# Per-image dynamic convolution followed by focused linear attention over a batch

A Trainium2 kernel in raw Bass, and a series of changes to it. Each change is traced through the code, then its result is given.

The kernel runs five engine programs side by side, and every cross-engine order is an explicit semaphore wait against an exact count. The sync engine streams planes, pixels, tap tables and residuals into SBUF and stores `x1` and `out`; TensorE convolves, projects and transposes into PSUM, VectorE, ScalarE and GpSimd prepare operands, and VectorE and ScalarE empty the banks. Group statistics come from `bn_stats` records in `ST`, which `bn_aggr` joins in `deviations`. Images are software-pipelined: while image b is in attention, image b+1 has its attention input prepared, image b+2 is convolved and image b+3 has its pixel statistics taken. Single tiles and two-slot buffers are recycled by counts that start with a credit, such as `Y_CR` on `y_rdy`.

## The inputs

The reference program's inputs, by name, type and shape:

~~~text
x: float32 [16, 256, 64, 64]
L0_conv_base_kernel: float32 [8, 32, 32, 3, 3]
L0_conv_ap_w1: float32 [64, 256]
L0_conv_ap_b1: float32 [64]
L0_conv_ap_w2: float32 [8, 64]
L0_conv_ap_b2: float32 [8]
L0_conv_meta_w1: float32 [64, 256]
L0_conv_meta_b1: float32 [64]
L0_conv_meta_w2: float32 [256, 64]
L0_conv_meta_b2: float32 [256]
L1_conv_Wq: float32 [256, 256]
L1_conv_bq: float32 [256]
L1_conv_Wkv: float32 [512, 256]
L1_conv_bkv: float32 [512]
L1_conv_Wproj: float32 [256, 256]
L1_conv_bproj: float32 [256]
L1_conv_dwc_w: float32 [32, 1, 5, 5]
L1_conv_dwc_b: float32 [32]
L1_conv_scale_param: float32 [1, 1, 256]
~~~

## The kernel

This version passes the check below. Parts that the changes do not touch are left out, as marked.

~~~python
import concourse.bass as bass
from concourse import mybir
from contextlib import ExitStack
def conv_then_focused_attention(
    nc: bass.Bass,
    xp: bass.AP,
    xr: bass.AP,
    conv_w: bass.AP,
    mlp_w1: bass.AP,
    mlp_b1: bass.AP,
    mlp_w2: bass.AP,
    mlp_b2: bass.AP,
    wqkv: bass.AP,
    bqkv: bass.AP,
    head_scale: bass.AP,
    wproj: bass.AP,
    bproj: bass.AP,
    bproj_patch: bass.AP,
    toeplitz: bass.AP,
    dw_taps: bass.AP,
    dw_b: bass.AP,
    mats: bass.AP,
# ... lines 23 to 25 left out
):
    f32, f16 = mybir.dt.float32, mybir.dt.float16
    ALU = mybir.AluOpType
    ACT = mybir.ActivationFunctionType
    AX = mybir.AxisListType
    RMAX = bass.bass_isa.ReduceOp.max
    B, C, N = out.shape[0], out.shape[1], out.shape[2] * out.shape[3]
    P = 128
    HALVES = C // P
    UNIT = 512
    NU = N // UNIT
    TPU = UNIT // P
    NT = N // P
    HD = 32
    HEADS = C // HD
    HPH = HEADS // HALVES
    TAPS = 9
    GROUPS = 8
    GPH = GROUPS // HALVES
    PW = 34
    PLANE = 33 * PW
    PIX = N // 4
    PAIRS = 2 * NU
    XS = 64.0
    GN_EPS = 1e-5
    FOCUS_EPS = 1e-6
    TINY = 1e-30
    KVC = P + HPH
    QUARTER_PI = 0.7853981633974483
    HALF_PI = 1.5707963267948966
    ctx = ExitStack()
    with ctx:
        def sb(name, shape, dt=f32):
            return ctx.enter_context(nc.sbuf_tensor(name, shape, dt))
        def pb(name):
            return ctx.enter_context(nc.psum_tensor(name, [P, 512], f32))
        def sem(name):
            return ctx.enter_context(nc.semaphore(name))
        x1 = nc.dram_tensor("x1", (B, C, 4, PIX), f32).ap()
        XHL = sb("XHL", [P, 2, HALVES, N], f16)
        V = sb("V", [P, HD, 2, NT * HEADS], f16)
        FM = V[:, :, :, :].rearrange("p c a n -> p (c a n)").bitcast(f32).rearrange("p (c n) -> p c n", c=HD)
        TP = sb("TP", [P, HD, 3, 2, P], f16)
        WQ = sb("WQ", [P, 2, HALVES, 3 * C], f16)
        BQ = sb("BQ", [P, 3 * C], f16)
        ONES = sb("ONES", [P, P], f16)
        WP = sb("WP", [P, 2, HALVES, C], f16)
        FL = sb("FL", [P, C])
        BD = sb("BD", [P, GPH, 2 * HALVES, 2, 4 * 2 * HD], f16)
        NOT = sb("NOT", [32, P + 2], f16)
        KB = sb("KB", [P, HALVES, TAPS, HD])
        W1 = sb("W1", [P, HALVES, P])
        W2 = sb("W2", [P, C])
        MATS = sb("MATS", [P, 3, P])
        ID, GM, SAME = (MATS[:, i, :] for i in range(3))
        MASK = sb("MASK", [P, GPH])
        KVS = sb("KVS", [P, HALVES, KVC])
        COEF = sb("COEF", [P, TAPS, HALVES * TAPS])
        K23 = sb("K23", [P, 2, 2, 512])
        K2, K3 = K23[:, 0], K23[:, 1]
        VT = sb("VT", [P, 2, 2, HALVES, P + 2])
        QT = VT[:, :, :, :, :].rearrange("p a b c d -> p (a b c d)")[:, 0:1024].rearrange(
            "p (a h n) -> p a h n", a=2, h=HALVES)
        PL = sb("PL", [P, PLANE])
        SL = sb("SL", [P, 2, 2, PLANE], f16)
        VF = V[:, :, :, :].rearrange("p c a n -> p (c a n)").bitcast(f32)
# ... lines 92 to 94 left out
        U = U2[:, :, :].rearrange("p s (h m y x) -> p s h m y x", h=HALVES, m=4, y=4)
        UF = U2[:, :, :].rearrange("p s (h n) -> p s h n", h=HALVES)
        RX = sb("RX", [P, HALVES * TAPS * HD + 4 * HALVES * 2 * 3 * 2 * HD // 2])
        X2 = RX[:, 0:2 * PIX].rearrange("p (s n) -> p s n", s=2)
        ROT = RX[:, 0:HALVES * TAPS * HD].rearrange("p (h t o) -> p h t o", h=HALVES, t=TAPS)
        RHL = RX[:, HALVES * TAPS * HD:].bitcast(f16).rearrange(
            "p (v a h s y n) -> p v a h s y n", v=2, a=2, h=HALVES, s=2, y=3)
        RTMP = RX[:, HALVES * TAPS * HD:2 * HALVES * TAPS * HD].rearrange("p (h t o) -> p h t o", h=HALVES, t=TAPS)
        XR = sb("XR", [P, 4, PIX])
        O = XR[:, 0, :].rearrange("p (a n) -> p a n", a=2)
        OT = XR[:, 1, :].bitcast(f16).rearrange("p (a h n) -> p a h n", a=2, h=HALVES)
        R = XR[:, 2:4, :].rearrange("p s (h m n) -> p s h m n", h=HALVES, m=4)
        B1 = sb("B1", [P, 1])
        B2 = sb("B2", [P, 2, HALVES])
        BP = sb("BP", [P, HALVES])
        BPC = sb("BPC", [P, GROUPS])
        DWB = sb("DWB", [P, HD])
        CK = sb("CK", [P, 2])
        GRID = sb("GRID", [P, 2, 2, HALVES, TAPS])
        XX, XY = GRID[:, 0], GRID[:, 1]
        ST = sb("ST", [P, 2, GROUPS, 2, 6])
        MV = sb("MV", [P, 2, GROUPS, 2])
        GS = sb("GS", [P, 7, 2 * GROUPS])
        MEAN, DEV, SPREAD, VAR, ROOT, STD, RSTD = (GS[:, i, :] for i in range(7))
        SB = sb("SB", [P, 2, 3, GROUPS])
        PR0 = sb("PR0", [P, 2, GROUPS])
        POOLED = sb("POOLED", [P, HALVES])
        MODM = sb("MODM", [P, HALVES, GPH])
        MODC = sb("MODC", [P, GROUPS])
        PR = sb("PR", [P, 3, HALVES])
        SC1, BI1, BSC = (PR[:, i, :] for i in range(3))
        HID = sb("HID", [P, 3])
        ZB = sb("ZB", [P, 4, HALVES])
        SIN = sb("SIN", [P, 3, HALVES])
        TT = sb("TT", [P, 2, HALVES, TAPS])
        TU = sb("TU", [P, 2, HALVES, TAPS])
        TW = sb("TW", [P, 3, 2, HALVES * TAPS])
        S2 = sb("S2", [P, TPU])
        S6 = sb("S6", [P, TPU])
        RATIO = sb("RATIO", [P, 2, TPU])
        NORM = sb("NORM", [P, TPU])
        Z = sb("Z", [P, 2, HEADS])
        SCAL = sb("SCAL", [P, 24])
        def col(i):
            return SCAL[:, i:i + 1]
# ... lines 140 to 142 left out
        F = [pb("F0"), pb("F1")]
        VAB = ctx.enter_context(nc.psum_tensor("VAB", [P, 2, 512], f32))
        VA = [VAB[:, 0, :], VAB[:, 1, :]]
        T = [pb("T0"), pb("T1")]
        PP = pb("PP")
        DW = [F[0], F[1], VA[0], VA[1]]
        SM = pb("SM")
# ... lines 150 to 203 left out
        VLO_CR, FM_CR, O_CR, OL_CR, Y_CR = 2, 4, 2, 2, 2
        AT_CR, OUT_CR, QT_CR, Z_CR = 1, 1, 1, 4
        N_W, N_C = 8, 8
        Y_OUT = 16 * HALVES
        X1_IN = 16 * 4
        X2_CR = X1_IN
        N_CHAIN, N_UNIT = 26, 5
        N_ROT = 27
        N_WR = 14
        block = ctx.enter_context(nc.Block())
        TF = XHL[:, :, :, :].rearrange("p a h n -> p (a h n)").bitcast(f32)
# ... lines 215 to 219 left out
        W_A, W_B, W_C, W_D, W_E, W_F = (TF[:, 4096 + 256 * i:4352 + 256 * i] for i in range(6))
# ... lines 221 to 223 left out
        CHUNKS = HD * 3 * P // PIX
        TPM = TP[:, :, :, :, :].rearrange("p c k a n -> p (c k) a n")
        KS = K23[:, :, :, :].rearrange("p k a n -> p k (a n)")
        def taps_tile(i):
            return U2[:, i % 2, :] if i % 4 < 2 else KS[:, i % 2, :]
        def alive(u):
            return lambda d: 0 <= 2 * u + d < PAIRS
        def carry(eng):
            eng.sem_inc(carried, 1)
        IN_SLOT = (3, 3, 2)
        def early(c):
            return isinstance(c, int) and c < 2
        def plane_tile(c, g):
# ... lines 237 to 239 left out
        def pixel_tile(c, g):
            return XR[:, g % 4, :] if early(c) else X2[:, g % 2, :]
# ... lines 242 to 272 left out
        def _(sp):
# ... lines 274 to 278 left out
            def load_planes(c, g):
                if early(c):
                    sp.dma_start(PL0[:, g % 3, :], xp[c, g, :, :]).then_inc(xp_in[g % 3], 16)
                else:
                    sp.dma_start(PL[:, :], xp[bass.ds(c, 1), g, :, :].rearrange("b p n -> (b p) n")
                                 ).then_inc(pl_in, 16)
            def load_pixels(c, g):
                s = xr_in[g % 4] if early(c) else x2_in[g % 2]
                sp.dma_start(pixel_tile(c, g), xr[bass.ds(c, 1), g, :, :].rearrange("b p n -> (b p) n")
                             ).then_inc(s, 16)
            def load_stats(c, g):
                sp.dma_start(stats_tile(c, g), xr[bass.ds(c, 1), g, :, :].rearrange("b p n -> (b p) n")
                             ).then_inc(stats_sem(c, g)[0], 16)
            def load_taps(i):
                if i >= 4:
                    sp.wait_ge(tp_dve, i - 3)
                    carry(sp)
                sp.dma_start(taps_tile(i), toeplitz[:, i * PIX:(i + 1) * PIX]).then_inc(taps_in[i % 4], 16)
# ... lines 297 to 301 left out
            def next_unit(c, u):
                sp.wait_ge(l_rdy, 2 * NU * c + HALVES * (u - 1))
                carry(sp)
                load_unit(c, u)
            def load_residual(b, u):
                sp.wait_ge(y_out[u % 2], Y_OUT * (b * NU // 2 + u // 2 + OUT_CR))
                carry(sp)
                for h in range(HALVES):
                    sp.dma_start(R[:, u % 2, h, :, :],
                                 x1u[bass.ds(b, 1), :, h, :, P * u:P * (u + 1)].rearrange("b p m n -> (b p) m n")
                                 ).then_inc(r_in[u % 2], 16)
            def store_x1(c, g):
                sp.wait_ge(shifted, GROUPS * c + g + 1)
                carry(sp)
                s = x1_out[g % 4] if early(c) else x2_out[g % 2]
                for m in range(4):
                    sp.dma_start(x1[bass.ds(c, 1), HD * g:HD * (g + 1), m, :].rearrange("b c n -> (b c) n"),
                                 pixel_tile(c, g)[HD * m:HD * (m + 1), :]).then_inc(s, 16)
            def store(b, u, h):
                sp.wait_ge(y_rdy, (b * NU + u) * HALVES + h + 1 + Y_CR)
                carry(sp)
                sp.dma_start(ov[bass.ds(b, 1), :, h, :, P * u:P * (u + 1)].rearrange("b p m n -> (b p) m n"),
                             R[:, u % 2, h, :, :]).then_inc(y_out[u % 2], 16)
            def weights(c):
                sp.wait_ge(wr_rdy, N_WR * (c + 1))
                carry(sp)
                if not early(c) or c:
                    sp.wait_ge(conv_full, 2 * GROUPS * c)
                    carry(sp)
                for j in range(GPH // 2 if early(c) else GPH):
                    weight_block(sp, j)
            def planes_after(c, g, before):
                sp.wait_ge(cl_rdy, before)
                carry(sp)
                load_planes(c, g)
            def pixels_after(c, g):
                if early(c):
                    sp.wait_ge(x1_out[g % 4], X1_IN * (2 * c + g // 4))
                else:
                    sp.wait_ge(x2_out[g % 2], X2_CR + X1_IN * (4 * (c - 2) + g // 2))
                carry(sp)
                load_pixels(c, g)
            def first_convolution():
                for g in range(3):
                    planes_after(0, g + 3, g + 1)
                for g in range(GROUPS):
                    if g < 4:
                        load_taps(2 * g + 4)
                        load_taps(2 * g + 5)
                    store_x1(0, g)
                    if g + 6 < GROUPS:
                        planes_after(0, g + 6, g + 4)
                    if 1 <= g <= 4:
                        pixels_after(0, g + 3)
                    if g == 3:
                        for k in range(3):
                            planes_after(1, k, GROUPS - (k == 0))
                weights(1)
                for g in range(4):
                    pixels_after(1, g)
            def second_convolution():
                for g in range(3):
# ... lines 364 to 377 left out
                for g in range(GROUPS):
                    store_x1(1, g)
                    if g + 6 < GROUPS:
                        planes_after(1, g + 6, GROUPS + g + 4)
                    if g < 2:
                        for k in (4 + 2 * g, 5 + 2 * g):
                            sp.wait_ge(s0_rdy, 2 * (2 * GROUPS + k - 4) + 2)
                            carry(sp)
                            load_stats(2, k)
                    if 1 <= g <= 4:
                        pixels_after(1, g + 3)
                    if 3 <= g <= 5:
                        for u in (2 * g - 4, 2 * g - 3):
                            next_unit(0, u)
                for s in range(4):
                    sp.wait_ge(x1_out[s], X1_IN * 4)
                    carry(sp)
            def step(b, u, p, s1, s2):
                if p == 0:
                    if s2 and 2 <= u < GROUPS:
                        pixels_after(b + 2, u)
                    if 3 <= u <= NU:
                        load_residual(b, u - 1)
                else:
                    if 2 <= u < NU + 2:
                        store(b, u - 2, 0)
                        store(b, u - 2, 1)
                    if s1 and 3 <= u <= NU:
                        next_unit(b + 1, u - 1)
                    if s2 and 1 <= u <= GROUPS:
                        store_x1(b + 2, u - 1)
                    if s2 and u + 2 < GROUPS:
                        planes_after(b + 2, u + 2, GROUPS * (b + 2) + u + 2)
            def batch(b, ahead):
                s1, s2, s3 = ahead >= 1, ahead >= 2, ahead >= 3
                if s2:
                    planes_after(b + 2, 0, GROUPS * (b + 2))
                for s in range(2):
                    sp.wait_ge(y_out[s], Y_OUT * (b * NU // 2 + OUT_CR))
                    carry(sp)
                if s3:
                    for g in range(4):
                        load_stats(b + 3, g)
                if s1:
# ... lines 422 to 426 left out
                    for u in range(2):
                        load_unit(b + 1, u)
                if s2:
                    weights(b + 2)
                if s3:
                    for g in range(4, GROUPS):
                        sp.wait_ge(s0_rdy, 2 * (GROUPS * (b + 3) + g - 4) + 2)
                        carry(sp)
                        load_stats(b + 3, g)
                if s2:
                    sp.wait_ge(wt_in, 256 * (b + 3))
                    carry(sp)
                    for g in range(2):
                        load_pixels(b + 2, g)
                    planes_after(b + 2, 1, GROUPS * (b + 2) + 1)
                if s3:
                    sp.wait_ge(s0_rdy, 2 * GROUPS * (b + 4))
                    carry(sp)
                for u in range(2):
# ... lines 446 to 469 left out
            for g in range(4):
                sp.wait_ge(s0_rdy, 2 * g + 2)
                carry(sp)
                load_stats(1, g)
            sp.wait_ge(s0_rdy, 12)
            carry(sp)
            for i in range(4):
                load_taps(i)
            for g in range(4, GROUPS):
                sp.wait_ge(s0_rdy, 2 * (GROUPS + g - 4) + 2)
                carry(sp)
                load_stats(1, g)
            weights(0)
            for g in range(4):
                sp.wait_ge(s0_rdy, 2 * (GROUPS + g + 4) + 2)
                carry(sp)
                load_pixels(0, g)
# ... lines 487 to 496 left out
        def _(pool):
# ... lines 498 to 575 left out
            def batch(b, ahead):
                s1, s2 = ahead >= 1, ahead >= 2
                if s2:
                    rotation(b + 2)
                    conv_low(b + 2, 0)
                pool.wait_ge(fm_rdy, HD * (b + 1) + FM_CR)
                for u in range(NU + 1):
                    for p in range(2):
                        if u:
                            add_depthwise(b, u - 1, p)
                        if s1 and u >= 3:
                            attn_input(b + 1, u - 3, p)
                        if s2 and p == 1 and u + 1 < GROUPS:
                            conv_low(b + 2, u + 1)
                if s1:
                    pool.wait_ge(attn_full, (b + 1) * NT + AT_CR)
                    carry(pool)
                    ones()
                    for u in (NU + 1, NU + 2):
                        for p in range(2):
                            attn_input(b + 1, u - 3, p)
# ... lines 597 to 602 left out
            for g in range(3):
                conv_low(0, g)
            rotation(1, lambda j: conv_low(0, 3 + j // 2) if j in (0, 2, 4, 6) else None)
            conv_low(0, 7)
            for g in range(3):
# ... lines 608 to 620 left out
        def _(dve):
            v = nc.vector
            steps = [0, 0, 0]
            SET, LINK, UNIT_LINK = 0, 1, 2
            def setup(ins):
                steps[SET] += 1
                ins.then_inc(set_chain, 1)
                dve.wait_ge(set_chain, steps[SET])
            for t in (ONES, BQ, KVS, HID, NOT, ST):
                setup(v.memset(t[:], XS if t is ONES else 1.0 if t is ST else 0.0))
            setup(v.memset(CK[:, :], HALF_PI))
            for s, n in ((x1_rdy, X1_CR), (f_max, MAX_CR), (f_cube, CUBE_CR), (v_lo, VLO_CR), (o_rdy, O_CR),
                         (ol_rdy, OL_CR), (cube_used, USED_CR), (z_rdy, Z_CR),
                         (y_rdy, Y_CR), (attn_full, AT_CR), (qt_rdy, QT_CR)):
                dve.sem_inc(s, n)
            def over(dst, src, top):
# ... lines 637 to 644 left out
            def scaled_kernels():
                dve.wait_ge(set_pool, 2)
                over(a_r, m_k, 4096.0)
                setup(v.tensor_scalar(conv_fac, a_r, XS, None, ALU.mult))
                setup(v.reciprocal(conv_fac, conv_fac))
                setup(v.tensor_scalar(KB[:, :, :, :], KB[:, :, :, :], a_r, None, ALU.mult))
                dve.sem_inc(kb_rdy, 1)
# ... lines 652 to 689 left out
            def scales():
                setup(v.tensor_tensor(m_w, m_w, m_b, ALU.max))
                over(a_w, m_w, 16384.0)
                setup(v.tensor_scalar(inv_a, a_w, XS, None, ALU.mult))
                setup(v.tensor_scalar(den_eps, inv_a, FOCUS_EPS, None, ALU.mult))
                setup(v.tensor_tensor(den_eps, den_eps, den_eps, ALU.mult))
                setup(v.reciprocal(inv_a, inv_a))
                setup(v.tensor_tensor(inv_a2, inv_a, inv_a, ALU.mult))
                setup(v.tensor_scalar(v_bound, m_v, 16600.0, m_bv, ALU.mult, ALU.add))
                over(a_v, v_bound, 32768.0)
                setup(v.tensor_tensor(v_fac, inv_a, a_v, ALU.mult))
                setup(v.tensor_tensor(fm_fac, a_v, a_t, ALU.mult))
                setup(v.reciprocal(fm_fac, fm_fac))
                setup(v.tensor_scalar(spare, s_t, 1.0, None, ALU.add))
                setup(v.tensor_scalar(spare, spare, v_bound, m_db, ALU.mult, ALU.add))
                over(a_o, spare, 32768.0)
                over(a_p, m_p, 16384.0)
                setup(v.tensor_tensor(out_fac, a_o, a_p, ALU.mult))
                setup(v.reciprocal(out_fac, out_fac))
                setup(v.tensor_scalar(spare, a_w, XS * FOCUS_EPS, None, ALU.mult))
                setup(v.tensor_scalar(FL[:, :], W_B, spare, None, ALU.mult))
                dve.sem_inc(ready, 1)
# ... lines 712 to 715 left out
            def split_bias():
                split(bq32, bh16, bl16, a_w)
                setup(v.tensor_copy(BQ[0:1, :], bh16[0:1, :]))
                setup(v.tensor_copy(BQ[32:33, :], bl16[32:33, :]))
# ... lines 720 to 724 left out
            def link(k, ins):
                steps[LINK] += 1
                ins.then_inc(chain, 1)
                dve.wait_ge(chain, k * N_CHAIN + steps[LINK])
            def both(row):
                return row.rearrange("p (l g) -> p l g", l=2)
            def deviations(k, pixels, results):
                steps[LINK] = 0
                dve.wait_ge(s0_rdy, pixels)
                carry(dve)
                if not early(k):
                    dve.wait_ge(s1_rdy, results)
                    carry(dve)
                for layer in range(2):
                    for g in range(GROUPS):
                        ins = v.bn_aggr(MV[:, layer, g, :], ST[:, layer, g, :, :].rearrange("p q s -> p (q s)"))
                        if (layer, g) != (1, GROUPS - 1):
                            steps[LINK] += 1
                            ins.then_inc(chain, 1)
                link(k, ins)
                v.tensor_copy(both(DEV), MV[:, :, :, 0]).then_inc(mean_rdy, 1)
            def spreads(k):
                dve.wait_ge(mean_mm, k + 1)
                link(k, v.tensor_copy(MEAN, SM[:, 0:16]))
                link(k, v.tensor_tensor(DEV, DEV, MEAN, ALU.subtract))
                link(k, v.tensor_tensor(SPREAD, DEV, DEV, ALU.mult))
                v.tensor_tensor(both(SPREAD), both(SPREAD), MV[:, :, :, 1], ALU.add).then_inc(spread_rdy, 1)
            def variance(k):
                dve.wait_ge(spread_mm, k + 1)
                v.tensor_scalar(VAR, SM[:, 16:32], GN_EPS, None, ALU.add).then_inc(var_rdy, 1)
            def deviation_out(k, c):
# ... lines 756 to 760 left out
                link(k, v.reciprocal(RSTD, STD))
                if c is not None:
                    v.tensor_tensor(SB[:, 0, 2, :], DEV[:, 0:8], RSTD[:, 0:8], ALU.mult).then_inc(patch_rdy, 1)
            def scale_and_bias(k):
                sc, bi = (SB[:, :, i, :] for i in range(2))
                link(k, v.tensor_scalar(sc, both(RSTD), XS, None, ALU.mult))
                link(k, v.scalar_tensor_tensor(bi, both(MEAN), -1.0, sc, ALU.mult, ALU.mult))
                assert steps[LINK] == N_CHAIN, steps
            def unit_norms(c):
                steps[UNIT_LINK] = 0
                def unit_link(ins, wait=True):
                    steps[UNIT_LINK] += 1
                    ins.then_inc(unit_chain, 1)
                    if wait:
                        dve.wait_ge(unit_chain, c * N_UNIT + steps[UNIT_LINK])
                for j in range(GPH):
                    r = slice(32 * j, 32 * j + 32)
                    unit_link(v.tensor_copy(PR[r, 0:2, :], SB[r, 1, 0:2, :].rearrange(
                        "p i (h g) -> p i h g", h=HALVES)[:, :, :, j]), j == GPH - 1)
                unit_link(v.tensor_tensor(BSC, BP[:, :], SC1, ALU.mult))
                v.tensor_tensor(BI1, BI1, BSC, ALU.subtract).then_inc(norm_rdy[1], 1)
                assert steps[UNIT_LINK] == N_UNIT, steps
# ... lines 783 to 803 left out
            def modulation_back(c):
                dve.wait_ge(mod_mm, c + 1)
                v.tensor_copy(MODC[:, :], SM[:, 56:64]).then_inc(modc_rdy, 1)
            def take_norms(c):
                v.tensor_copy(PR0[:, :, :], SB[:, 0, 0:2, :]).then_inc(norm_rdy[0], 1)
            def pixel_stats(c, g):
                s, n = stats_sem(c, g)
                dve.wait_ge(s, n)
                carry(dve)
                for q in range(2):
                    v.bn_stats(ST[:, 0, g, q, :], stats_tile(c, g)[:, UNIT * q:UNIT * (q + 1)]).then_inc(s0_rdy, 1)
            def high(c, g):
                dve.wait_ge(cx_main, GROUPS * c + g + 1)
                rows = plane_tile(c, g).rearrange("p (r c) -> p r c", c=PW)
                for p in range(2):
                    v.memset(rows[64 * p:64 * p + 64, 32 * p, :], 0.0).then_inc(cx_rdy, 1)
                for p in range(4):
                    v.memset(rows[32 * p:32 * p + 32, 1 - p // 2:33 - p // 2, 32 * (p % 2)], 0.0).then_inc(cx_rdy, 1)
                slots = 3 if early(c) else 2
                if g >= slots:
                    dve.wait_ge(conv_full, 2 * (GROUPS * c + g - slots) + 2)
                dve.wait_ge(cx_rdy, 6 * (GROUPS * c + g + 1))
                v.tensor_copy(half_tile(c, g)[:, 0, :], plane_tile(c, g)).then_inc(ch_rdy, 1)
            def conv_out(c, k):
                g, q = divmod(k, 2)
                if k == 0:
                    dve.wait_ge(modc_rdy, c + 1)
                wait_pixels(dve, c, g)
                dve.wait_ge(conv_full, 2 * GROUPS * c + k + 1)
                tile = pixel_tile(c, g)[:, UNIT * q:UNIT * (q + 1)]
                v.scalar_tensor_tensor(tile, conv_bank(c, q)[:, :], MODC[:, g:g + 1], tile, ALU.mult, ALU.add
                                       ).then_inc(x1_rdy, 1)
            def result_stats(c, k):
                g, q = divmod(k, 2)
                dve.wait_ge(x1_rdy, 2 * GROUPS * c + k + 1 + X1_CR)
                v.bn_stats(ST[:, 1, g, q, :], pixel_tile(c, g)[:, UNIT * q:UNIT * (q + 1)]).then_inc(s1_rdy, 1)
            def attn_input(c, u, h, first):
                if not first:
# ... lines 842 to 914 left out
            def finish(b, u, h):
                dve.wait_ge(y_full, (b * NU + u) * HALVES + h + 1)
                dve.wait_ge(r_in[u % 2], Y_OUT * (b * NU // 2 + u // 2 + 1))
                r = R[:, u % 2, h, :, :].rearrange("p m n -> p (m n)")
                v.scalar_tensor_tensor(r, PP[:, :], out_fac, r, ALU.mult, ALU.add).then_inc(y_rdy, 1)
            def low_out(b, u, p):
                m = b * PAIRS + 2 * u + p
                dve.wait_ge(oh_rdy, m + 1)
                hi, lo = (OT[:, i, :, 2 * P * p:2 * P * (p + 1)] for i in range(2))
                v.scalar_tensor_tensor(lo, T[1][:, :].rearrange("p (h n) -> p h n", h=HALVES), a_o, hi, ALU.mult,
                                       ALU.subtract).then_inc(ol_rdy, 1)
            def step_q(b, u, p, live, nxt, keys=False, conv=False):
                n = b * 2 * PAIRS + PAIRS + 2 * u + p
                k = 2 * u + p - 1
# ... lines 929 to 950 left out
                if live(p) or keys:
                    cube(n, p)
                if p == 0 and live(-4):
                    finish(b, u - 2, 0)
                if keys and p == 1:
                    scale_k(n - 1, 0)
            def tail(k, c):
                deviation_out(k, c)
                channel_means(c)
                scale_and_bias(k)
                hidden(c)
                heads(c)
            def batch(b, ahead):
                s1, s2, s3 = ahead >= 1, ahead >= 2, ahead >= 3
                low_v(b, 0, 0)
                with dve.Fori(1, 5) as u:
                    for p in range(2):
                        step_kv(b, u, p)
                for u in range(5, NU):
                    for p in range(2):
                        step_kv(b, u, p)
                        if s2 and 2 * u + p == 11:
                            modulation(b + 2)
                        if s2 and 2 * u + p == 13:
                            modulation_back(b + 2)
                n = b * 2 * PAIRS + PAIRS - 1
                ratio(n, 1, S2, S6)
                scale_k(n, 1)
                low_v(b, NU - 1, 1)
                if s3:
                    pixel_stats(b + 3, 0)
                state(b)
                if s3:
                    for g in range(1, GROUPS):
                        pixel_stats(b + 3, g)
                if s2:
                    high(b + 2, 0)
                k = b + 4
                if s1:
                    deviations(k, 2 * GROUPS * (b + 4 if s3 else B), 2 * GROUPS * (b + 2))
                    spreads(k)
                    variance(k)
                if s3:
                    tail(k, b + 3)
                elif s1:
                    deviation_out(k, None)
                    scale_and_bias(k)
                if s1:
                    unit_norms(b + 1)
                for u in range(NU + 3):
                    for p in range(2):
                        step_q(b, u, p, alive(u), s1 and u >= 3, s1 and u == NU, s2)
                if s3:
                    take_norms(b + 3)
            dve.wait_ge(w_in, 16 * N_W)
            softplus()
            largest_weights()
            dve.wait_ge(c_in, 16 * N_C)
            largest_kernel()
            for g in range(GROUPS):
                pixel_stats(0, g)
            scaled_kernels()
            deviations(0, 2 * GROUPS, 0)
            spreads(0)
            variance(0)
            tail(0, 0)
            take_norms(0)
            modulation(0)
            modulation_back(0)
            for g in range(3):
                high(0, g)
            largest_biases()
            scales()
            for g in range(GROUPS):
                pixel_stats(1, g)
            deviations(1, 4 * GROUPS, 0)
            spreads(1)
            variance(1)
            tail(1, 1)
            for h in range(HALVES):
                split(wq32[:, h, :], WQ[:, 0, h, :], WQ[:, 1, h, :], a_w)
            for i in range(4):
                low_taps(i)
            for g in range(GROUPS):
                for q in range(2):
                    conv_out(0, 2 * g + q)
                    if q == 0 and g + 3 < GROUPS:
                        high(0, g + 3)
                    result_stats(0, 2 * g + q)
                    if q == 1 and g + 4 == GROUPS:
                        take_norms(1)
                    if q == 1 and g == 0:
                        split_bias()
                    if q == 1 and g == 1:
                        split(wp32, WP[:, 0], WP[:, 1], a_p)
                    if 2 <= g < 6:
                        low_taps(2 * g + q)
            dve.sem_inc(ready, 1)
            modulation(1)
            for g in range(3):
                high(1, g)
            modulation_back(1)
            deviations(2, 4 * GROUPS, 2 * GROUPS)
            for g in range(GROUPS):
                for q in range(2):
                    conv_out(1, 2 * g + q)
                    if q == 0 and g + 3 < GROUPS:
                        high(1, g + 3)
                    result_stats(1, 2 * g + q)
# ... lines 1060 to 1068 left out
                    variance(2)
                if g == 2:
                    deviation_out(2, None)
                    scale_and_bias(2)
                    unit_norms(0)
                if g == 3:
                    deviations(3, 6 * GROUPS, 3 * GROUPS)
                if g == 4:
                    spreads(3)
                if g == 5:
                    variance(3)
                if g == 6:
                    deviation_out(3, 2)
# ... lines 1082 to 1097 left out
        def _(act):
# ... lines 1099 to 1111 left out
            def squash(c):
                if not (early(c) and c == 0):
                    act.wait_ge(rot_chain, N_ROT * (c - 1) + 2)
                act.wait_ge(zb_rdy, c + 1)
# ... lines 1116 to 1186 left out
            def high_out(b, u, p):
                act.wait_ge(ot_full, b * PAIRS + 2 * u + p + 1)
                a.activation(OT[:, 0, :, 2 * P * p:2 * P * (p + 1)],
                             T[1][:, :].rearrange("p (h n) -> p h n", h=HALVES), ACT.Copy, scale=a_o
                             ).then_inc(oh_rdy, 1)
            def step_q(b, u, p, live, nxt, keys=False, conv=False):
                n = b * 2 * PAIRS + PAIRS + 2 * u + p
                if nxt:
                    attn_input(b + 1, u - 3, p)
                if live(p - 3):
                    high_out(b, u - 2 + p, 1 - p)
                if live(p) or keys:
                    squares(n, p)
                if live(p - 1):
                    norms(n - 1, 1 - p, den_eps)
                    transposed_q(b, u - 1 + p, 1 - p)
                elif keys:
                    norms(n - 1, 1 - p, inv_a2)
                if live(p) or keys:
                    sixths(n, p)
                if conv and p == 0 and u + 1 < GROUPS:
                    planes(b + 2, u + 1)
                if conv and p == 1 and 1 <= u <= GROUPS:
                    shift(b + 2, u - 1)
            def shift(c, g):
                act.wait_ge(s1_rdy, 2 * (GROUPS * c + g) + 2)
                tile = pixel_tile(c, g)
                a.activation(tile, tile, ACT.Identity, bias=BPC[:, g:g + 1]).then_inc(shifted, 1)
            def batch(b, ahead):
                s1, s2 = ahead >= 1, ahead >= 2
                for p in range(2):
                    copy_v(b, 0, p)
                with act.Fori(1, NU) as u:
                    for p in range(2):
                        step_kv(b, u, p)
                norms(b * 2 * PAIRS + PAIRS - 1, 1, inv_a2)
                depthwise(b, ahead)
                if s1:
                    act.wait_ge(norm_rdy[1], b + 2)
                for u in range(NU + 3):
                    for p in range(2):
                        step_q(b, u, p, alive(u), s1 and u >= 3, s1 and u == NU, s2)
# ... lines 1229 to 1286 left out
        def _(pe):
            t_ = nc.tensor
            def group_mean(k):
                pe.wait_ge(mean_rdy, k + 1)
                t_.matmul(SM[:, 0:16], GM, DEV, start=True, stop=True).then_inc(mean_mm, 1)
            def group_spread(k):
                pe.wait_ge(spread_rdy, k + 1)
                t_.matmul(SM[:, 16:32], GM, SPREAD, start=True, stop=True).then_inc(spread_mm, 1)
            def patch_mean(c):
                pe.wait_ge(patch_rdy, c + 1)
                t_.matmul(SM[:, 32:40], SAME, SB[:, 0, 2, :], start=True, stop=True).then_inc(patch_mm, 1)
            def hidden(c):
                pe.wait_ge(pooled_rdy, GPH * (c + 1))
# ... lines 1300 to 1312 left out
            PASSES = ((0, 0), (0, 1), (1, 0))
            def convolve(c, g, q):
                h, j = divmod(g, GPH)
                n = 2 * (GROUPS * c + g) + q
                if q == 0:
                    pe.wait_ge(ch_rdy, GROUPS * c + g + 1)
                    pe.wait_ge(cl_rdy, GROUPS * c + g + 1)
                pe.wait_ge(x1_rdy, n + (1 if early(c) else X1_CR))
                half = half_tile(c, g).rearrange("p a (r c) -> p a r c", c=PW)
                k = 0
                for wa, xa in PASSES:
                    for sy in range(2):
                        for sx in range(2):
                            ins = t_.matmul(conv_bank(c, q)[:, :],
                                            BD[:, j, HALVES * wa + h, sx, P * sy:P * (sy + 1)],
                                            half[:, xa, 16 * q + sy:16 * q + sy + 16, sx:sx + 32],
                                            start=(k == 0), stop=(k == 11))
                            k += 1
                ins.then_inc(conv_full, 1)
            def project(b, u, p, bank, c0):
                for t in range(2):
# ... lines 1334 to 1340 left out
                    ins = t_.matmul(o, ONES[:, :], BQ[:, c0:c0 + C], start=False, stop=True)
                ins.then_inc(f_full if bank is F else v_full, 1)
            def accumulate_state(b, u, p):
                m = b * PAIRS + 2 * u + p
# ... lines 1345 to 1351 left out
            def keys(b, u, p):
                pe.wait_ge(f_cube, b * 2 * PAIRS + 2 * u + p + 1)
                pe.wait_ge(h_rdy, b * 2 * NU + HALVES * (u + 1))
                pe.wait_ge(l_rdy, b * 2 * NU + HALVES * (u + 1))
                project(b, u, p, F, C)
# ... lines 1357 to 1386 left out
            def transpose_q(b, u, p):
                n = b * 2 * PAIRS + PAIRS + 2 * u + p
                pe.wait_ge(f_cube, n + 1 + CUBE_CR)
                pe.wait_ge(qt_rdy, b * PAIRS + 2 * u + p + QT_CR)
                for h in range(HALVES):
                    for t in range(2):
                        ins = t_.transpose(T[0][:, (2 * h + t) * P:(2 * h + t + 1) * P],
                                           K3[:, p, t * C + h * P:t * C + (h + 1) * P], ID)
                ins.then_inc(cube_used, 1)
            def attention(b, u, p):
                pe.wait_ge(qt_rdy, b * PAIRS + 2 * u + p + 1 + QT_CR)
                pe.wait_ge(z_rdy, 4 * (b * PAIRS + 2 * u + p) + Z_CR)
                for t in range(2):
                    for h in range(HALVES):
                        ins = t_.matmul(VA[t][:, h * KVC:(h + 1) * KVC], QT[:, p, h, t * P:(t + 1) * P],
                                        KVS[:, h, :], start=True, stop=True)
                    ins.then_inc(attn_full, 1)
            def transpose_o(b, u, p):
                pe.wait_ge(o_rdy, b * NT + u * TPU + 2 * p + 2 + O_CR)
                pe.wait_ge(ol_rdy, b * PAIRS + 2 * u + p + OL_CR)
                for h in range(HALVES):
                    for t in range(2):
                        ins = t_.transpose(T[1][:, (2 * h + t) * P:(2 * h + t + 1) * P],
                                           O[:, p, t * C + h * P:t * C + (h + 1) * P], ID)
                ins.then_inc(ot_full, 1)
            def output(b, u, h):
                pe.wait_ge(ol_rdy, b * PAIRS + 2 * (u + 1) + OL_CR)
                pe.wait_ge(y_rdy, (b * NU + u) * HALVES + h + Y_CR)
                k = 0
                for kk in range(HALVES):
                    for wa, xa in PASSES:
                        ins = t_.matmul(PP[:, :], WP[:, wa, kk, h * P:(h + 1) * P],
                                        OT[:, xa, kk, :].rearrange("p (y m x) -> p m y x", y=4, m=4),
                                        start=(k == 0), stop=(k == 5))
                        k += 1
                ins.then_inc(y_full, 1)
            def step_q(b, u, p, live, conv, nxt):
                if p == 1 and live(-4):
                    output(b, u - 2, 1)
                if live(p - 2):
                    attention(b, u - 1, p)
                if live(p - 3):
                    transpose_o(b, u - 2 + p, 1 - p)
                if live(p):
                    pe.wait_ge(f_cube, b * 2 * PAIRS + PAIRS + 2 * u + p + 1)
                    project(b, u, p, F, 0)
                elif nxt and u == NU:
                    keys(b + 1, 0, p)
                if live(p - 1):
                    transpose_q(b, u - 1 + p, 1 - p)
                if p == 0 and live(-4):
                    output(b, u - 2, 0)
                if conv and u < GROUPS:
                    convolve(b + 2, u, p)
                if nxt and u == NU + 1:
                    if p == 0:
                        pe.wait_ge(o_rdy, 2 * PAIRS * (b + 1) + O_CR)
                        carry(pe)
                    values(b + 1, 0, p)
            def batch(b, ahead):
                s1, s2, s3 = ahead >= 1, ahead >= 2, ahead >= 3
                pe.wait_ge(ol_rdy, b * PAIRS + OL_CR)
                pe.wait_ge(qt_rdy, b * PAIRS + QT_CR)
                for h in range(HALVES):
                    t_.matmul(T[h][:, 0:P + 2], ONES[0:32, :], NOT[:, :], start=True, stop=False)
                pe.wait_ge(ones_rdy, b + 1)
                carry(pe)
# ... lines 1454 to 1456 left out
                for u in range(5, NU):
                    for p in range(2):
                        step_kv(b, u, p)
                        if s2 and 2 * u + p == 12:
                            pe.wait_ge(x1_rdy, 2 * GROUPS * (b + 2) + X1_CR)
                            modulation(b + 2)
                for p in range(2):
                    accumulate_state(b, NU - 1, p)
                for h in range(HALVES):
                    fin = t_.matmul(T[h][:, 0:P + 2], ONES[0:32, :], NOT[:, :], start=False, stop=True)
                fin.then_inc(state_full, 1)
                pe.wait_ge(v_lo, PAIRS * (b + 1) + VLO_CR)
# ... lines 1469 to 1473 left out
                pe.wait_ge(state_rdy, 4 * HPH * (b + 1))
                if s2:
                    if s3:
                        pe.wait_ge(zb_rdy, b + 4)
                    pe.wait_ge(root_rdy, b + 5)
# ... lines 1479 to 1522 left out
def kernel(x, L0_conv_base_kernel, L0_conv_ap_w1, L0_conv_ap_b1, L0_conv_ap_w2, L0_conv_ap_b2, L0_conv_meta_w1,
# ... lines 1524 to 1529 left out
    B, C, H, W = x.shape
    G, HD = L0_conv_base_kernel.shape[0:2]
# ... lines 1532 to 1550 left out
    arrays = {
# ... lines 1552 to 1565 left out
        "bproj_patch": np.tile(np.asarray(L1_conv_bproj).reshape(G, HD).T, (4, 1)),
# ... lines 1567 to 1575 left out
    args = [nc.dram_tensor(n, v.shape, mb.dt.from_np(v.dtype), kind="ExternalInput").ap() for n, v in arrays.items()]
    out = nc.dram_tensor("out", (B, C, 4, H * W // 4), mb.dt.float32, kind="ExternalOutput").ap()
# ... lines 1578 to 1582 left out
~~~

## The check

Each version is built for the chip and then run in the instruction-level simulator with its race detector on. The run must end, and the outputs must be finite and agree with the reference within bounds. A version can fail by a data race (a PSUM bank conflict among them), a semaphore race, a deadlock, NaN or inf, wrong values, a read of memory that it has not written, or a refusal by the build. The simulator fills memory that was never written with NaN and refuses most reads of bytes that still belong to an earlier tile.

## Change 1, to the kernel above

~~~diff
--- before.py
+++ after.py
@@ -345,15 +345,15 @@
                 for g in range(3):
                     planes_after(0, g + 3, g + 1)
                 for g in range(GROUPS):
-                    if g < 4:
-                        load_taps(2 * g + 4)
-                        load_taps(2 * g + 5)
                     store_x1(0, g)
                     if g + 6 < GROUPS:
                         planes_after(0, g + 6, g + 4)
                     if 1 <= g <= 4:
                         pixels_after(0, g + 3)
-                    if g == 3:
+                    if 1 <= g <= 4:
+                        load_taps(2 * g + 2)
+                        load_taps(2 * g + 3)
+                    if g == 5:
                         for k in range(3):
                             planes_after(1, k, GROUPS - (k == 0))
                 weights(1)
@@ -627,7 +627,7 @@
                 ins.then_inc(set_chain, 1)
                 dve.wait_ge(set_chain, steps[SET])
             for t in (ONES, BQ, KVS, HID, NOT, ST):
-                setup(v.memset(t[:], XS if t is ONES else 1.0 if t is ST else 0.0))
+                setup(v.memset(t[:], XS if t is ONES else 0.0))
             setup(v.memset(CK[:, :], HALF_PI))
             for s, n in ((x1_rdy, X1_CR), (f_max, MAX_CR), (f_cube, CUBE_CR), (v_lo, VLO_CR), (o_rdy, O_CR),
                          (ol_rdy, OL_CR), (cube_used, USED_CR), (z_rdy, Z_CR),
@@ -728,13 +728,8 @@
                 dve.wait_ge(chain, k * N_CHAIN + steps[LINK])
             def both(row):
                 return row.rearrange("p (l g) -> p l g", l=2)
-            def deviations(k, pixels, results):
+            def deviations(k):
                 steps[LINK] = 0
-                dve.wait_ge(s0_rdy, pixels)
-                carry(dve)
-                if not early(k):
-                    dve.wait_ge(s1_rdy, results)
-                    carry(dve)
                 for layer in range(2):
                     for g in range(GROUPS):
                         ins = v.bn_aggr(MV[:, layer, g, :], ST[:, layer, g, :, :].rearrange("p q s -> p (q s)"))
@@ -987,7 +982,7 @@
                     high(b + 2, 0)
                 k = b + 4
                 if s1:
-                    deviations(k, 2 * GROUPS * (b + 4 if s3 else B), 2 * GROUPS * (b + 2))
+                    deviations(k)
                     spreads(k)
                     variance(k)
                 if s3:
@@ -1010,7 +1005,7 @@
             for g in range(GROUPS):
                 pixel_stats(0, g)
             scaled_kernels()
-            deviations(0, 2 * GROUPS, 0)
+            deviations(0)
             spreads(0)
             variance(0)
             tail(0, 0)
@@ -1023,7 +1018,7 @@
             scales()
             for g in range(GROUPS):
                 pixel_stats(1, g)
-            deviations(1, 4 * GROUPS, 0)
+            deviations(1)
             spreads(1)
             variance(1)
             tail(1, 1)
@@ -1037,7 +1032,7 @@
                     if q == 0 and g + 3 < GROUPS:
                         high(0, g + 3)
                     result_stats(0, 2 * g + q)
-                    if q == 1 and g + 4 == GROUPS:
+                    if q == 1 and g + 3 == GROUPS:
                         take_norms(1)
                     if q == 1 and g == 0:
                         split_bias()
@@ -1050,7 +1045,7 @@
             for g in range(3):
                 high(1, g)
             modulation_back(1)
-            deviations(2, 4 * GROUPS, 2 * GROUPS)
+            deviations(2)
             for g in range(GROUPS):
                 for q in range(2):
                     conv_out(1, 2 * g + q)
@@ -1072,7 +1067,7 @@
                     scale_and_bias(2)
                     unit_norms(0)
                 if g == 3:
-                    deviations(3, 6 * GROUPS, 3 * GROUPS)
+                    deviations(3)
                 if g == 4:
                     spreads(3)
                 if g == 5:
~~~

The change delays image 0's tap loads and image 1's plane loads, drops the `s0_rdy` and `s1_rdy` waits from `deviations`, clears `ST` to 0.0 instead of 1.0, and runs `take_norms(1)` one group later. Two things are to be checked: whether `bn_aggr` yields finite values from every `ST` entry that no `bn_stats` has yet written, and whether every `bn_stats` write to `ST` completes before `bn_aggr` reads it.

Layer 0 of `ST` is written by `pixel_stats`. Layer 1 is written by `result_stats`, which VectorE first reaches in the loop after `tail(1, 1)`. `deviations(0)` comes before that and runs `for layer in range(2)`, so its last eight `bn_aggr` read records that hold only the memset. A mean over two records weighs each by the element count it carries and divides by the total. Records of zeros give a total of 0, and 0/0 is NaN. `v.tensor_copy(both(DEV), MV[:, :, :, 0])` then takes sixteen means per partition, the eight of layer 1 all NaN.

Image 0's sixteen `bn_stats` precede `scaled_kernels`, whose `setup` calls wait on `set_chain` behind them in the same queue; those are ordered. For image 1, `load_stats(1, 7)` waits for `s0_rdy` at 2 * (8 + 3) + 2 = 24, which covers groups 0 to 3 only. Groups 4 to 7 reach `deviations(1)` with no wait. That is a second fault, but `deviations(0)` runs earlier, so the NaN is met first.

Verdict: it produces NaN or inf.

Result: the version produced NaN or inf.

~~~text
NonfiniteError: MV has 1024 nan elements, 50%
~~~

## Change 2, to the kernel above

~~~diff
--- before.py
+++ after.py
@@ -1409,22 +1409,25 @@
                         ins = t_.transpose(T[1][:, (2 * h + t) * P:(2 * h + t + 1) * P],
                                            O[:, p, t * C + h * P:t * C + (h + 1) * P], ID)
                 ins.then_inc(ot_full, 1)
-            def output(b, u, h):
-                pe.wait_ge(ol_rdy, b * PAIRS + 2 * (u + 1) + OL_CR)
-                pe.wait_ge(y_rdy, (b * NU + u) * HALVES + h + Y_CR)
-                k = 0
-                for kk in range(HALVES):
-                    for wa, xa in PASSES:
-                        ins = t_.matmul(PP[:, :], WP[:, wa, kk, h * P:(h + 1) * P],
-                                        OT[:, xa, kk, :].rearrange("p (y m x) -> p m y x", y=4, m=4),
-                                        start=(k == 0), stop=(k == 5))
-                        k += 1
+            def output(b, u, p):
+                m = b * PAIRS + 2 * u + p
+                pe.wait_ge(ol_rdy, m + 1 + OL_CR)
+                pe.wait_ge(y_rdy, m + Y_CR)
+                for h in range(HALVES):
+                    k = 0
+                    for kk in range(HALVES):
+                        for wa, xa in PASSES:
+                            ins = t_.matmul(PP[:, h * C:(h + 1) * C], WP[:, wa, kk, h * P:(h + 1) * P],
+                                            OT[:, xa, kk, 2 * P * p:2 * P * (p + 1)].rearrange(
+                                                "p (y m x) -> p m y x", y=2, m=4),
+                                            start=(k == 0), stop=(k == 5))
+                            k += 1
                 ins.then_inc(y_full, 1)
             def step_q(b, u, p, live, conv, nxt):
-                if p == 1 and live(-4):
-                    output(b, u - 2, 1)
                 if live(p - 2):
                     attention(b, u - 1, p)
+                if live(p - 4):
+                    output(b, u - 2, p)
                 if live(p - 3):
                     transpose_o(b, u - 2 + p, 1 - p)
                 if live(p):
@@ -1434,8 +1437,6 @@
                     keys(b + 1, 0, p)
                 if live(p - 1):
                     transpose_q(b, u - 1 + p, 1 - p)
-                if p == 0 and live(-4):
-                    output(b, u - 2, 0)
                 if conv and u < GROUPS:
                     convolve(b + 2, u, p)
                 if nxt and u == NU + 1:
~~~

The change makes each `output` call on the tensor engine compute both channel halves for one pair `p` of `OT` columns, placed side by side in `PP`, and moves the calls within `step_q`. Two things are to be checked: whether `finish` reads `PP` and updates `R` in the layout that `output` writes, and whether the second half's `start=True` matmul leaves the first half's sums in `PP` intact.

`finish(b, u, h)` is untouched. It takes all 512 columns of `PP` as channel half h, adds them to `R[:, u % 2, h, :, :]` flattened as `p (m n)`, and so reads column 128 * m + n as sub-image m, pixel n. The new `output(b, u, p)` puts half h at columns 256 * h onward, ordered m, then two rows y, then 32 x, for one pair p only. Column 64 is now m = 1, first row, yet `finish` adds it to m = 0, n = 64. Column 256 belongs to half 1, yet `finish(b, u, 0)` adds it to half 0 at m = 2. The counts still match one for one, because `m + Y_CR` has the old value, so nothing stalls and misplaced sums are stored.

`PP` is one bank of 512 fp32. The second half's `start=True` comes after the first half's six matmuls are complete. The Trainium skill's page "PSUM — Partial Sum Buffer" states that such a start clears the written bits of the bank, not its data, so the first half stays intact. The layout alone makes the output wrong.

Verdict: it gives wrong values.

Result: the version gave wrong values.

~~~text
output 0 (16, 256, 64, 64): relative error 1.078e+00 (under 2e-2 is asked for); farthest at (6, 153, 56, 39): -7.491198539733887 for 5.9300665855407715
~~~

## Change 3, to the kernel above

~~~diff
--- before.py
+++ after.py
@@ -353,7 +353,10 @@
                         planes_after(0, g + 6, g + 4)
                     if 1 <= g <= 4:
                         pixels_after(0, g + 3)
-                    if g == 3:
+                    if 1 <= g <= 4:
+                        load_taps(2 * g + 2)
+                        load_taps(2 * g + 3)
+                    if g == 5:
                         for k in range(3):
                             planes_after(1, k, GROUPS - (k == 0))
                 weights(1)
~~~

The change adds `load_taps` calls for groups 1 to 4 of `first_convolution`, keeps the existing calls, and moves image 1's first plane loads from group 3 to group 5. Two things are to be checked: whether each `load_taps` write to a `taps_tile` and its `taps_in` count stay ordered with the `low_taps` reads, and whether nothing that `store_x1(0, 5)` waits for needs image 1's planes.

The kept calls load chunks 4 and 5 at g = 0, then 6 and 7, 8 and 9, 10 and 11. The added ones load 2g + 2 and 2g + 3 for g = 1 to 4, which are chunks 4 to 11 once more. At g = 1 SP therefore issues `load_taps(4)` a second time, into `U2[:, 0, :]`, the tile that `low_taps(4)` reads. Its wait is `tp_dve` at 4 - 3 = 1, a count for `low_taps(0)`. VectorE runs `low_taps(4)` at g = 2, after `result_stats(0, 4)`, while the latest VectorE work that SP has waited for is `result_stats(0, 3)`, behind `shifted` at 2. Nothing orders this write against that read.

The counts shift as well: `taps_in[0]` took 16 each for chunks 0, 4 and 8, and now reaches 48 with the second chunk 4, before chunk 8 has landed. That can mislead a chip too.

Image 1's planes follow `store_x1(0, 5)`, which needs `s1_rdy` at 12. In SP's program they come four trips after the unordered tap load, so the race on `U2` comes first.

Verdict: it fails with a data race.

Result: the version failed with a data race.

~~~text
RaceCondition: Single-core race (core 0)
WRITE(U2) without proper synchronization with prior op READ(U2) which is DVE instruction #256, but this WRITE is only synchronized with DVE instructions through #243. The current op is SDMA packets on HWDGE queue of SP (qSPDynamicHW) engines 0,1,2,3,4,5,6,7,8,9,10,11,12,13,14,15 (#69 on engine 0).
Prior Instruction I-3245 : DVE TensorScalarPtr wait:S[tp_act]>=5 out=[dt.float16@TP_set+8320:[[24576, 128], [256, 8], [1, 128]]] in=[dt.float32@U2_set:[[2048, 128], [1, 1024]], dt.float32@SCAL_set+15:[[24, 128], [1, 1]], dt.float16@TP_set+8192:[[24576, 128], [256, 8], [1, 128]]] op0=AluOpType.mult reverse0=False op1=AluOpType.subtract reverse1=False apply_transpose=False is_tensor_scalar_addr=False is_scalar_tensor_tensor=True is_tensor_tensor_scan=False negate_second_output=False  update:S[tp_dve]++1
[cut]
~~~

## Change 4, to the kernel above

~~~diff
--- before.py
+++ after.py
@@ -345,15 +345,15 @@
                 for g in range(3):
                     planes_after(0, g + 3, g + 1)
                 for g in range(GROUPS):
-                    if g < 4:
-                        load_taps(2 * g + 4)
-                        load_taps(2 * g + 5)
                     store_x1(0, g)
                     if g + 6 < GROUPS:
                         planes_after(0, g + 6, g + 4)
                     if 1 <= g <= 4:
                         pixels_after(0, g + 3)
-                    if g == 3:
+                    if 1 <= g <= 4:
+                        load_taps(2 * g + 2)
+                        load_taps(2 * g + 3)
+                    if g == 5:
                         for k in range(3):
                             planes_after(1, k, GROUPS - (k == 0))
                 weights(1)
@@ -728,13 +728,8 @@
                 dve.wait_ge(chain, k * N_CHAIN + steps[LINK])
             def both(row):
                 return row.rearrange("p (l g) -> p l g", l=2)
-            def deviations(k, pixels, results):
+            def deviations(k):
                 steps[LINK] = 0
-                dve.wait_ge(s0_rdy, pixels)
-                carry(dve)
-                if not early(k):
-                    dve.wait_ge(s1_rdy, results)
-                    carry(dve)
                 for layer in range(2):
                     for g in range(GROUPS):
                         ins = v.bn_aggr(MV[:, layer, g, :], ST[:, layer, g, :, :].rearrange("p q s -> p (q s)"))
@@ -987,7 +982,7 @@
                     high(b + 2, 0)
                 k = b + 4
                 if s1:
-                    deviations(k, 2 * GROUPS * (b + 4 if s3 else B), 2 * GROUPS * (b + 2))
+                    deviations(k)
                     spreads(k)
                     variance(k)
                 if s3:
@@ -1010,7 +1005,7 @@
             for g in range(GROUPS):
                 pixel_stats(0, g)
             scaled_kernels()
-            deviations(0, 2 * GROUPS, 0)
+            deviations(0)
             spreads(0)
             variance(0)
             tail(0, 0)
@@ -1023,7 +1018,7 @@
             scales()
             for g in range(GROUPS):
                 pixel_stats(1, g)
-            deviations(1, 4 * GROUPS, 0)
+            deviations(1)
             spreads(1)
             variance(1)
             tail(1, 1)
@@ -1037,7 +1032,7 @@
                     if q == 0 and g + 3 < GROUPS:
                         high(0, g + 3)
                     result_stats(0, 2 * g + q)
-                    if q == 1 and g + 4 == GROUPS:
+                    if q == 1 and g + 3 == GROUPS:
                         take_norms(1)
                     if q == 1 and g == 0:
                         split_bias()
@@ -1050,7 +1045,7 @@
             for g in range(3):
                 high(1, g)
             modulation_back(1)
-            deviations(2, 4 * GROUPS, 2 * GROUPS)
+            deviations(2)
             for g in range(GROUPS):
                 for q in range(2):
                     conv_out(1, 2 * g + q)
@@ -1072,7 +1067,7 @@
                     scale_and_bias(2)
                     unit_norms(0)
                 if g == 3:
-                    deviations(3, 6 * GROUPS, 3 * GROUPS)
+                    deviations(3)
                 if g == 4:
                     spreads(3)
                 if g == 5:
~~~

The change delays image 0's tap loads and image 1's plane loads, drops the `s0_rdy` and `s1_rdy` waits from `deviations`, and runs `take_norms(1)` one group later. Two things are to be checked: whether every `bn_stats` write to `ST` is ordered before the `bn_aggr` that reads it, and whether the new order of `store_x1`, `load_taps` and `planes_after` in `first_convolution` closes no cycle of waits.

Before `deviations(0)`, `scaled_kernels` waits on `set_chain` for instructions queued behind image 0's `bn_stats`, so those are ordered. Between `scales` and `deviations(1)` stand only the `pixel_stats(1, g)` calls. The load that `pixel_stats(1, 7)` awaits was issued after `s0_rdy` reached 2 * (8 + 3) + 2 = 24: sixteen counts from image 0 and eight from groups 0 to 3. The first `bn_stats` of group 4 raises `s0_rdy` to 25, which VectorE no longer waits for, and the `bn_aggr` of layer 0, group 4 reads that record. The read of `ST` has no semaphore behind it.

The Trainium skill's page "VectorE: DVE Perf Modes" measured stale reads between consecutive Vector ops, removed by one op in between. At least ten lie in between here, but the race detector, like AWS's compiler by that page, asks for a semaphore all the same.

In `first_convolution`, `store_x1(0, 0)` needs `shifted`, hence `s1_rdy`, hence `result_stats(0, 1)`, which VectorE issues after `deviations(1)`. SP has not passed its first store when the race is met.

Verdict: it fails with a data race.

Result: the version failed with a data race.

~~~text
RaceCondition: Single-core race (core 0)
READ(ST) without proper synchronization with prior op WRITE(ST) which is DVE instruction #161, but this READ is only synchronized with DVE instructions through #160.
Prior Instruction I-3054 : DVE BNStats out=[dt.float32@ST_set+48:[[192, 128], [1, 6]]] in=[dt.float32@XR_set:[[4096, 128], [1, 512]]]  update:S[s0_rdy]++1
Current Instruction I-3072 : DVE BNStatsAggregate out=[dt.float32@MV_set+8:[[32, 128], [1, 2]]] in=[dt.float32@ST_set+48:[[192, 128], [1, 12]]]  update:S[chain]++1
~~~

## Change 5, to the kernel above

~~~diff
--- before.py
+++ after.py
@@ -394,18 +394,18 @@
                     carry(sp)
             def step(b, u, p, s1, s2):
                 if p == 0:
-                    if s2 and 2 <= u < GROUPS:
-                        pixels_after(b + 2, u)
                     if 3 <= u <= NU:
                         load_residual(b, u - 1)
+                    if s2 and 1 <= u <= GROUPS:
+                        store_x1(b + 2, u - 1)
                 else:
+                    if s2 and 2 <= u + 1 < GROUPS:
+                        pixels_after(b + 2, u + 1)
                     if 2 <= u < NU + 2:
                         store(b, u - 2, 0)
                         store(b, u - 2, 1)
                     if s1 and 3 <= u <= NU:
                         next_unit(b + 1, u - 1)
-                    if s2 and 1 <= u <= GROUPS:
-                        store_x1(b + 2, u - 1)
                     if s2 and u + 2 < GROUPS:
                         planes_after(b + 2, u + 2, GROUPS * (b + 2) + u + 2)
             def batch(b, ahead):
~~~

The change moves `store_x1` in the sync engine's `step` from the second half-step to the first, and `pixels_after` from the first half-step to the preceding second one. Two things are to be checked: whether `shifted` can reach the count for `store_x1` without any transfer now queued behind it, and whether each `pixels_after` load into `X2` still follows completion of the `store_x1` reading that slot.

Write c for b + 2. `store_x1(c, u - 1)` waits for `shifted`, raised by ScalarE's `shift(b + 2, u - 1)` in its step u, p = 1. That needs `s1_rdy` for group u - 1, whose `convolve` TensorE issued in step u - 1. ScalarE's `planes(b + 2, u + 1)` of step u uses a plane that SP queued in step u - 1, and pixels of group u now leave there too. Behind the store are pixels of group u + 1, the plane of group u + 2, which ScalarE takes in step u + 1, unit u - 1 of the next image, which `attn_input` takes in step u + 2, and the output store of unit u - 2, which frees the `R` slot that `load_residual(b, u)` fills in step u + 1. None feeds this shift.

`pixels_after(c, u + 1)` waits for `x2_out` at 64 + 64 * (4 * (c - 2) + (u + 1) // 2), and each `store_x1` adds four times 16 = 64. The last store in that slot is group u - 1, now issued in the half-step before. Group 2 follows `store_x1(c, 0)` at u = 1; group 7 follows `store_x1(c, 5)` at u = 6. Each load follows its store's completion.

Verdict: it passes the check.

Result: the version passed the check.
